# A change to a kernel

A Trainium2 kernel in raw Bass. Each change is traced through the code before it is run; then its result is given, and at the end why.

## The inputs

The reference program's inputs, by name, type and shape:

~~~text
x: float32 [128, 128, 128]
adj: int32 [128, 128, 128]
L0_gnn_W: float32 [128, 128]
L0_gnn_a_1: float32 [128, 1]
L0_gnn_a_2: float32 [128, 1]
L0_gnn_a_12: float32 [128, 128]
L0_gnn_W_1: float32 [128, 128]
L0_gnn_W_2: float32 [128, 128]
L0_ffn_W1: float32 [128, 512]
L0_ffn_b1: float32 [512]
L0_ffn_Wg: float32 [512, 8]
L0_ffn_bg: float32 [8]
L0_ffn_Wd: float32 [8, 512, 128]
L0_ffn_bd: float32 [8, 128]
~~~

## The kernel

This version passes the check below. Parts that the changes do not touch are left out, as marked.

~~~python
from contextlib import ExitStack
import concourse.bass as bass
from concourse import mybir
F32 = mybir.dt.float32
I32 = mybir.dt.int32
BF16 = mybir.dt.bfloat16
ALU = mybir.AluOpType
ACT = mybir.ActivationFunctionType
AX = mybir.AxisListType
QUAD = 32
P = 128
TPG = 4
RING = 4
SLOPE = 0.2
NEG = -9.0e15
OPEN = 1.0e30
EPS = 1e-5
ROW = 132
PROB, TOKEN, MEAN, RSTD = 128, 129, 130, 131
class Group:
    def __init__(self, n, ring):
        self.n, self.ring = n, ring % RING
        self.two = self.ring % 2
def slots(eng, emit, n_groups, depth, peeled):
    looped = (n_groups - peeled) // RING * RING
    for t in range(peeled):
        emit(Group(t, t))
    with eng.Fori(peeled // RING, (peeled + looped) // RING) as k:
        for j in range(RING):
            emit(Group(k * RING + j, j))
    for t in range(peeled + looped, n_groups + depth):
        emit(Group(t, t))
def back(t, by, n_groups):
    n = t.n - by
    if isinstance(n, int) and not 0 <= n < n_groups:
        return None
    return Group(n, t.ring - by)
def after(eng, sem, g, ago=0, per=1, last=None):
    n = (g.n - ago + 1) * per
    if isinstance(n, int):
        if n <= 0:
            return
        if last is not None:
            n = min(n, last * per)
    eng.wait_ge(sem, n)
def build(nc, x, adj, g_w, g_a1, g_a2, g_a12, g_w1, g_w2, f_w1, f_b1, f_wg, f_bg, f_wd, f_bd, rows, out):
    NB = x.shape[0]
    C = x.shape[2]
    HID = f_w1.shape[1]
    NE = f_wd.shape[0]
    NCH = HID // P
    NG = NB // TPG
    N = TPG * P
    TOKENS = NB * P
    REGION = TOKENS + P
    NT = TOKENS // P + NE
    NQ = NT // TPG
    DEPTH1, PEEL1 = 7, 12
    DEPTH2, PEEL2 = 3, 8
    ctx = ExitStack()
    with ctx:
        def sb(name, shape, dt=F32):
            return ctx.enter_context(nc.sbuf_tensor(name, shape, dt))
        def sem(name):
            return ctx.enter_context(nc.semaphore(name))
        w_sb, a12_sb = sb("w_sb", [P, C]), sb("a12_sb", [P, C])
        a_sb = sb("a_sb", [P, 2])
        wT, a12T, a12wT = sb("wT", [P, C]), sb("a12T", [P, C]), sb("a12wT", [P, C])
        pair = sb("pair", [P, C])
        uv = sb("uv", [P, 2])
        w1g, w2g = sb("w1g", [P, C]), sb("w2g", [P, C])
        w1f = sb("w1f", [P, HID])
        b1f = sb("b1f", [P, NCH])
        wg = sb("wg", [P, NCH, QUAD])
        pick = sb("pick", [P, NE])
        bg = sb("bg", [P, NE])
        wd = sb("wd", [P, NE * NCH * C])
        bd = sb("bd", [1, NE * C])
        ident = sb("ident", [P, P])
        ones_row = sb("ones_row", [1, P])
        before = sb("before", [P, P], BF16)
        ones_bf = sb("ones_bf", [P, P], BF16)
        ones_f = sb("ones_f", [P, P])
        half = sb("half", [P, TPG])
        first = sb("first", [P, NE])
        carry_i = sb("carry_i", [P, NE], I32)
        carry = sb("carry", [P, NE])
        region0 = sb("region0", [P, NE])
        part_f = sb("part_f", [P, 1])
        part_i = sb("part_i", [P, 1], I32)
        upto = sb("upto", [P, NE, NE])
        tile_i = sb("tile_i", [P, NT], I32)
        tile_no = sb("tile_no", [P, NT])
        padrow = sb("padrow", [P, ROW])
# ... lines 95 to 98 left out
        turn = sb("turn", [1, RING])
# ... lines 100 to 124 left out
        xn2 = sb("xn2", [P, 2, TPG, C])
        xT = sb("xT", [P, 2, N])
        hT = sb("hT", [P, 2, NCH, N])
# ... lines 128 to 141 left out
        cnti = sb("cnti", [P, NE], I32)
        cntj = sb("cntj", [P, NE], I32)
        ntile = sb("ntile", [P, NE])
        upn = sb("upn", [P, NE, NE])
# ... lines 146 to 148 left out
        tex = sb("tex", [P, NT])
        tst = sb("tst", [P, NT])
        trow = sb("trow", [P, NT])
        trow2 = sb("trow2", [P, NT])
        row_tab = sb("row_tab", [P, NT], I32)
        wd_tab = sb("wd_tab", [P, NT], I32)
        padf = sb("padf", [P, NE])
        padi = sb("padi", [P, NE], I32)
        crow = rowb
        cxn, cxT, chT = xn2, xT, hT
        cout = xb
        ctok = desti
        ps = ctx.enter_context(nc.psum_tensor("ps", [P, 8, 512], F32))
        B_TR, B_G, B_L, B_F2, B_SM, B_H, B_HID = 0, 1, 2, 3, 4, 5, 6
        B_Y = 2
        ps_v = ps[:, B_SM, 0:TPG]
        ps_gate = ps[:, B_SM, 64:64 + TPG * NE].rearrange("p (t e) -> p t e", e=NE)
        ps_rank = ps[:, B_SM, 128:128 + TPG * NE].rearrange("p (t e) -> p t e", e=NE)
        ps_tot = ps[:, B_SM, 192:192 + NE]
        def bank(b):
            return ps[:, b, :].rearrange("p (t c) -> p t c", t=TPG)
        w_loaded = sem("w_loaded")
        consts = sem("consts")
        setup_pe, setup_dve = sem("setup_pe"), sem("setup_dve")
        x_in = [sem(f"x_in{i}") for i in range(RING)]
        adj_in = [sem(f"adj_in{i}") for i in range(2)]
        names = ["stats", "var_eps", "rstd_ok", "fn_ok", "fT_ps", "fT_ok", "g_ps", "gT_ok", "f2_ps", "f2_ok", "vcol_ok",
                 "lg_ps", "relu_ok", "mask_ok", "masked", "leaky_ok", "nmax_ok", "probs", "rsum_ok", "probs_n", "pT_ps", "pT_ok",
                 "hout_ps", "expm", "elu_neg", "elu_pos", "x2_ok", "bn_ok", "bn2_ok",
                 "stats2", "var_eps2", "rstd2_ok", "xn_ok", "xT_ps", "xT_ok", "hid_ps", "hid_ok",
                 "gcol_ps", "gS_ok", "gate_ps", "gl_ok", "gmx_ok", "gd_ok", "gate_exp", "gs_ok", "prob_ok", "hit0", "hit1", "hmx_ok", "hot_ok",
                 "rank_ps", "pos_ok", "tok_ok", "tok_next", "carried", "pos_hot", "dest_ok", "desti_ok"]
        S = {n: sem(n) for n in names}
        sent = [sem(f"sent{i}") for i in range(2)]
        pads_sent = sem("pads_sent")
        pad0_sent = sem("pad0_sent")
        tab = sem("tab")
        pads_ready = sem("pads_ready")
        rows_in = [sem(f"rows_in{i}") for i in range(RING)]
        out_sent = [sem(f"out_sent{i}") for i in range(2)]
        C_ = {n: sem("c_" + n) for n in ["xn", "xT_ps", "xT", "hid_ps", "hid", "y_ps", "out", "turn", "ids"]}
        def hold(eng, *waits):
            waits = [w for w in waits if w]
            for s, n in waits:
                eng.wait_ge(s, n)
            if any(not isinstance(n, int) for _, n in waits):
                one = spare[:, used_spare[0]:used_spare[0] + 1]
                used_spare[0] += 1
                if eng.engine == mybir.EngineType.Pool:
                    nc.gpsimd.tensor_tensor(one, half[0:1, 0:1], half[0:1, 0:1], ALU.add)
                else:
                    nc.vector.memset(one, 0.0)
        def plain(eng, wait):
            if wait:
                eng.wait_ge(*wait)
        def of(sem_, g, ago=0, per=1):
            n = (g.n - ago + 1) * per
            return None if isinstance(n, int) and n <= 0 else (sem_, n)
        def landed(sem_, g, per, ago=0):
            if isinstance(g.n, int):
                n = ((g.n - g.two) // 2 + 1 - ago // 2) * 16 * per
                return (sem_, n) if n > 0 else None
            return (sem_, (g.n + (2 - g.two - ago)) * (8 * per))
# ... lines 212 to 214 left out
        out_rows = out.rearrange("b n c -> (b n) c")
        N_LOADS = 14
        @block.sync
        def _(sp):
            sp.wait_ge(consts, 28)
            for dst, src in ((w_sb[:], g_w), (a12_sb[:], g_a12), (a_sb[:, 0:1], g_a1), (a_sb[:, 1:2], g_a2),
                             (w1g[:], g_w1), (w2g[:], g_w2), (w1f[:], f_w1),
                             (b1f[:], f_b1.rearrange("(h p) -> p h", p=P)),
                             (wg[:, :, 0:NE], f_wg.rearrange("(h p) e -> p h e", p=P)),
                             (bg[0:1, :], f_bg.rearrange("(o e) -> o e", o=1)),
                             (bd[:], f_bd.rearrange("(o e) c -> o (e c)", o=1))):
                sp.dma_start(dst, src, allow_slow_non_contiguous=True).then_inc(w_loaded, 16)
            sp.dma_start(wd[:].rearrange("p (e h c) -> p e h c", e=NE, h=NCH),
                         f_wd.rearrange("e (h p) c -> p e h c", p=P)).then_inc(w_loaded, 16)
            def load(t):
                g = back(t, 0, NG)
                if g is None:
                    return
                after(sp, S["elu_pos"], g, RING)
                sp.dma_start(xb[:, g.ring], x_g[g.n] if isinstance(g.n, int) else
                             x_g[bass.ds(g.n, 1)].rearrange("o n t c -> (o n) t c")).then_inc(x_in[g.ring], 16)
                after(sp, S["mask_ok"], g, 2)
                sp.dma_start(adjb[:, g.two], adj_g[g.n] if isinstance(g.n, int) else
                             adj_g[bass.ds(g.n, 1)].rearrange("o n t c -> (o n) t c")).then_inc(adj_in[g.two], 16)
            slots(sp, load, NG, 0, PEEL1)
            for s in sent:
                sp.wait_ge(s, 16 * TPG * NG // 2)
            sp.wait_ge(pads_sent, 16 * NE)
            sp.wait_ge(pad0_sent, 16)
            sp.wait_ge(tab, 14)
            def load_rows(t):
                q = back(t, 0, NQ)
                if q is None:
                    return
                after(sp, C_["out"], q, RING)
                for b in range(TPG):
                    r = sp.value_load(row_tab[0:1, bass.ds(q.n * TPG + b, 1)], min_val=0, max_val=NE * REGION)
                    sp.dma_start(crow[:, q.ring, b, :], rows[bass.ds(r, P), :]).then_inc(rows_in[q.ring], 16)
            slots(sp, load_rows, NQ, 0, PEEL2)
            for i in range(2):
                sp.wait_ge(out_sent[i], 16 * TPG * NQ // 2)
        @block.gpsimd
        def _(pool):
            nc.gpsimd.memset(ident[:], 0.0).then_inc(consts, 1)
            nc.gpsimd.memset(before[:], 0.0).then_inc(consts, 1)
            nc.gpsimd.memset(ones_bf[:], 1.0).then_inc(consts, 1)
            nc.gpsimd.memset(ones_row[:], 1.0).then_inc(consts, 1)
            nc.gpsimd.memset(half[:], -0.5).then_inc(consts, 1)
            nc.gpsimd.memset(upto[:], 1.0).then_inc(consts, 1)
# ... lines 264 to 292 left out
            def power(t, by, stats, var_eps, ve_, var_of, out_of, done, used):
                g = back(t, by, NG)
                if g is None:
                    return
                hold(pool, of(S[stats], g))
                nc.gpsimd.tensor_scalar(ve_[:, g.two], var_of(g), EPS, None, ALU.add).then_inc(S[var_eps], 1)
                hold(pool, of(S[var_eps], g), of(S[used], g, 2))
                nc.gpsimd.tensor_tensor(out_of(g), ve_[:, g.two], half[:], ALU.pow).then_inc(S[done], 1)
            def add(t):
                g = back(t, 4, NG)
                if g is None:
                    return
                after(pool, S["elu_pos"], g)
                after(pool, S["elu_neg"], g)
                plain(pool, landed(sent[g.two], g, TPG, RING))
                nc.gpsimd.tensor_tensor(rowb[:, g.ring, :, 0:C], ex[:, g.two], rr[:, g.two],
                                        ALU.add).then_inc(S["x2_ok"], 1)
            def send(t):
                g = back(t, 7, NG)
                if g is None:
                    return
                hold(pool, of(S["x2_ok"], g), of(S["tok_next"], g, 1))
                nc.gpsimd.tensor_copy(rowb[:, g.ring, :, TOKEN].bitcast(I32), tok[:]).then_inc(S["tok_ok"], 1)
                hold(pool, of(S["tok_ok"], g))
                nc.gpsimd.tensor_scalar(tok[:], tok[:], float(N), None, ALU.add).then_inc(S["tok_next"], 1)
                hold(pool, of(S["desti_ok"], g), of(S["prob_ok"], g), of(S["rstd2_ok"], g),
                     landed(sent[g.two], g, TPG, 2))
                for b in range(TPG):
                    nc.gpsimd.indirect_dma_start(
                        rows[:, :], bass.IndirectOffsetOnAxis(desti[:, g.ring, b:b + 1], 0), rowb[:, g.ring, b, :], None,
                        bounds_check=NE * REGION - 1, oob_is_err=False).then_inc(sent[g.two], 16)
            def slot(t):
                add(t)
                send(t)
                power(t, 4, "stats2", "var_eps2", ve2, lambda g: rowb[:, g.ring, :, RSTD],
                      lambda g: rowb[:, g.ring, :, RSTD], "rstd2_ok", "xn_ok")
                power(t, 0, "stats", "var_eps", ve, lambda g: mv[:, g.two, :, 1],
                      lambda g: rstd[:, g.two], "rstd_ok", "fn_ok")
            slots(pool, slot, NG, DEPTH1, PEEL1)
            pool.wait_ge(pads_ready, 2)
            for e in range(NE):
                nc.gpsimd.indirect_dma_start(
                    rows[:, :], bass.IndirectOffsetOnAxis(padi[:, e:e + 1], 0), padrow[:], None,
                    bounds_check=NE * REGION - 1, oob_is_err=False).then_inc(pads_sent, 16)
            def send_out(t):
                q = back(t, 3, NQ)
                if q is None:
                    return
                plain(pool, of(C_["out"], q))
                plain(pool, of(C_["ids"], q))
                plain(pool, landed(out_sent[q.two], q, TPG, 2))
                nc.gpsimd.tensor_tensor(turn[:, q.ring:q.ring + 1], half[0:1, 0:1], half[0:1, 0:1],
                                        ALU.add).then_inc(C_["turn"], 1)
                for b in range(TPG):
                    nc.gpsimd.indirect_dma_start(
                        out_rows[:, :],
                        bass.IndirectOffsetOnAxis(ctok[:, q.ring, b:b + 1], 0),
                        cout[:, q.ring, b, :], None,
                        bounds_check=TOKENS - 1, oob_is_err=False).then_inc(out_sent[q.two], 16)
            slots(pool, send_out, NQ, DEPTH2, PEEL2)
        @block.tensor
        def _(pe):
            pe.wait_ge(consts, 28)
            pe.wait_ge(w_loaded, 16 * 12)
            nc.tensor.transpose(ps[:, 0, 0:P], w_sb[:], ident[:])
            nc.tensor.transpose(ps[:, 0, P:2 * P], a12_sb[:], ident[:]).then_inc(setup_pe, 1)
            pe.wait_ge(setup_dve, 2)
            nc.tensor.matmul(ps[:, 1, 0:C], a12T[:], wT[:], start=True, stop=True)
            nc.tensor.matmul(ps[:, 1, 256:258], wT[:], a_sb[:], start=True, stop=True)
            nc.tensor.matmul(ps[:, 1, 320:320 + NE], ones_row[:], bg[0:1, :], start=True, stop=True).then_inc(setup_pe, 1)
            pe.wait_ge(setup_dve, 5)
            nc.tensor.matmul(ps[:, 2, 0:C], wT[:], a12wT[:], start=True, stop=True).then_inc(setup_pe, 1)
            pe.wait_ge(setup_dve, 6)
            def t_fT(t):
# ... lines 367 to 376 left out
            def t_g(t):
                g = back(t, 1, NG)
                if g is None:
                    return
                after(pe, S["fT_ok"], g)
                after(pe, S["gT_ok"], g, 1)
                after(pe, S["gS_ok"], g, 5)
                nc.tensor.matmul(ps[:, B_G, :], pair[:], fT[:, g.ring], start=True, stop=True).then_inc(S["g_ps"], 1)
            def t_f2(t):
                g = back(t, 1, NG)
# ... lines 387 to 395 left out
            def t_lg(t):
                g = back(t, 2, NG)
                if g is None:
                    return
                after(pe, S["gT_ok"], g)
                after(pe, S["leaky_ok"], g, 1)
                for b in range(TPG):
                    m = nc.tensor.matmul(bank(B_L)[:, b, :], gT[:, g.two, b * P:(b + 1) * P],
                                         fT[:, g.ring, b * P:(b + 1) * P], start=True, stop=True)
                m.then_inc(S["lg_ps"], 1)
            def t_pT(t):
                g = back(t, 3, NG)
                if g is None:
                    return
                after(pe, S["probs_n"], g)
                after(pe, S["xT_ok"], g, 2)
                after(pe, S["fT_ok"], g, -2, last=NG)
                for b in range(TPG):
                    m = nc.tensor.transpose(bank(B_TR)[:, b, :], pr[:, g.two, b, :], ident[:])
                m.then_inc(S["pT_ps"], 1)
# ... lines 416 to 428 left out
            def t_xT(t):
                g = back(t, 5, NG)
                if g is None:
                    return
                after(pe, S["xn_ok"], g)
                after(pe, S["pT_ok"], g, -1, last=NG)
                after(pe, S["fT_ok"], g, -3, last=NG)
                for b in range(TPG):
                    m = nc.tensor.transpose(bank(B_TR)[:, b, :], xn2[:, g.two, b, :], ident[:])
                m.then_inc(S["xT_ps"], 1)
            def t_hid(t, chunks):
                g = back(t, 5, NG)
                if g is None:
                    return
                after(pe, S["xT_ok"], g)
                for h in chunks:
                    n = g.n * NCH + h - 1
                    if not (isinstance(n, int) and n <= 0):
                        pe.wait_ge(S["hid_ok"], n)
                    nc.tensor.matmul(ps[:, B_HID + h % 2, :], w1f[:, h * P:(h + 1) * P], xT[:, g.two],
                                     start=True, stop=True).then_inc(S["hid_ps"], 1)
            def t_gcol(t):
                g = back(t, 5, NG)
                if g is None:
                    return
                after(pe, S["hid_ok"], g, 0, NCH)
                after(pe, S["gT_ok"], g, -4, last=NG)
                after(pe, S["gS_ok"], g, 1)
                for h in range(NCH):
                    m = nc.tensor.matmul(ps[QUAD * h:QUAD * (h + 1), B_G, :], wg[:, h, :], hT[:, g.two, h, :],
                                         start=True, stop=True)
                m.then_inc(S["gcol_ps"], 1)
# ... lines 461 to 486 left out
            def slot(t):
# ... lines 488 to 494 left out
                t_g(t)
                t_hid(t, (2,))
                t_hout(t)
                t_hid(t, (3,))
                t_f2(t)
                t_rank(t)
                t_gcol(t)
            slots(pe, slot, NG, DEPTH1, PEEL1)
            pe.wait_ge(tab, 14)
            def c_xT(t):
                q = back(t, 0, NQ)
                if q is None:
                    return
                after(pe, C_["xn"], q)
                after(pe, C_["xT"], q, 1)
                for b in range(TPG):
                    m = nc.tensor.transpose(bank(B_TR)[:, b, :], cxn[:, q.two, b, :], ident[:])
                m.then_inc(C_["xT_ps"], 1)
            def c_hid(t, chunks):
                q = back(t, 1, NQ)
                if q is None:
                    return
                after(pe, C_["xT"], q)
                for h in chunks:
                    n = q.n * NCH + h - 1
                    if not (isinstance(n, int) and n <= 0):
                        pe.wait_ge(C_["hid"], n)
                    nc.tensor.matmul(ps[:, B_HID + h % 2, :], w1f[:, h * P:(h + 1) * P], cxT[:, q.two],
                                     start=True, stop=True).then_inc(C_["hid_ps"], 1)
            def c_y(t, tiles):
                q = back(t, 2, NQ)
                if q is None:
                    return
                after(pe, C_["hid"], q, 0, NCH)
                after(pe, C_["out"], q, 2)
                for b in tiles:
                    w = pe.value_load(wd_tab[0:1, bass.ds(q.n * TPG + b, 1)], min_val=0, max_val=NE - 1)
                    nc.tensor.matmul(bank(B_Y + q.two)[:, b, :], ones_row[:], bd[0:1, bass.ds(w * C, C)],
                                     start=True, stop=False)
                    for h in range(NCH):
                        m = nc.tensor.matmul(bank(B_Y + q.two)[:, b, :], chT[:, q.two, h, b * P:(b + 1) * P],
                                             wd[:, bass.ds(w * (NCH * C) + h * C, C)], start=False,
                                             stop=(h == NCH - 1))
                    m.then_inc(C_["y_ps"], 1)
            def slot_c(t):
                c_y(t, (0, 1))
                c_hid(t, (0, 1))
                c_xT(t)
                c_y(t, (2, 3))
                c_hid(t, (2, 3))
            slots(pe, slot_c, NQ, DEPTH2, PEEL2)
        @block.scalar
        def _(act):
            act.wait_ge(setup_dve, 6)
            def a_fT(t):
                g = back(t, 1, NG)
                if g is None:
                    return
                after(act, S["fT_ps"], g)
                after(act, S["hout_ps"], g, RING)
                nc.scalar.copy(fT[:, g.ring], ps[:, B_TR, :]).then_inc(S["fT_ok"], 1)
            def a_gT(t):
                g = back(t, 1, NG)
                if g is None:
                    return
                after(act, S["g_ps"], g)
                after(act, S["lg_ps"], g, 2)
                nc.scalar.activation(gT[:, g.two], ps[:, B_G, :], ACT.Identity, bias=uv[:, 0:1]).then_inc(S["gT_ok"], 1)
            def a_mask(t):
                g = back(t, 1, NG)
                if g is None:
                    return
                plain(act, landed(adj_in[g.two], g, 1))
                after(act, S["masked"], g, 2)
                nc.scalar.activation(maskb[:, g.two], adjb[:, g.two], ACT.Copy, bias=-OPEN,
                                     scale=2.0 * OPEN).then_inc(S["mask_ok"], 1)
            def a_pT(t):
                g = back(t, 3, NG)
                if g is None:
                    return
                after(act, S["pT_ps"], g)
                after(act, S["hout_ps"], g, 2)
                nc.scalar.copy(pT[:, g.two], ps[:, B_TR, :]).then_inc(S["pT_ok"], 1)
            def a_gS(t):
                g = back(t, 5, NG)
                if g is None:
                    return
                after(act, S["gcol_ps"], g)
                after(act, S["gate_ps"], g, 2)
                nc.scalar.copy(gS[:, g.two], ps[:, B_G, :]).then_inc(S["gS_ok"], 1)
            def a_relu(t):
                g = back(t, 2, NG)
# ... lines 587 to 595 left out
            def a_exp(t):
                g = back(t, 3, NG)
                if g is None:
                    return
                after(act, S["nmax_ok"], g)
                after(act, S["pT_ps"], g, 2)
                after(act, S["rsum_ok"], g, 2)
                for b in range(TPG):
                    nc.scalar.activation(pr[:, g.two, b, :], lg[:, g.two, b, :], ACT.Exp, bias=nmax[:, g.two, b:b + 1],
                                         accum_out=psumr[:, g.two, b:b + 1]).then_inc(S["probs"], 1)
            def a_expm(t):
                g = back(t, 4, NG)
                if g is None:
                    return
                after(act, S["hout_ps"], g)
                after(act, S["x2_ok"], g, 2)
                nc.scalar.activation(ex[:, g.two], bank(B_H), ACT.Exp).then_inc(S["expm"], 1)
            def a_xT(t):
                g = back(t, 5, NG)
                if g is None:
                    return
                after(act, S["xT_ps"], g)
                after(act, S["hid_ps"], g, 2, NCH)
                nc.scalar.copy(xT[:, g.two], ps[:, B_TR, :]).then_inc(S["xT_ok"], 1)
            def a_gelu(t, chunks):
                g = back(t, 5, NG)
                if g is None:
                    return
                after(act, S["gcol_ps"], g, 2)
                for h in chunks:
                    act.wait_ge(S["hid_ps"], g.n * NCH + (h + 1))
                    nc.scalar.activation(hT[:, g.two, h, :], ps[:, B_HID + h % 2, :], ACT.Gelu,
                                         bias=b1f[:, h:h + 1]).then_inc(S["hid_ok"], 1)
            def a_gate(t):
                g = back(t, 6, NG)
                if g is None:
                    return
                after(act, S["gd_ok"], g)
                after(act, S["gs_ok"], g, 2)
                nc.scalar.activation(ge[:, g.two], gd[:, g.two], ACT.Exp).then_inc(S["gate_exp"], 1)
            def slot(t):
# ... lines 637 to 641 left out
                a_fT(t)
                a_gelu(t, (0,))
                a_pT(t)
                a_gelu(t, (1,))
                a_gT(t)
                a_gelu(t, (2, 3))
                a_mask(t)
                a_gS(t)
            slots(act, slot, NG, DEPTH1, PEEL1)
            def c_gelu(t):
                q = back(t, 1, NQ)
                if q is None:
                    return
                after(act, C_["y_ps"], q, 2, TPG)
                for h in range(NCH):
                    act.wait_ge(C_["hid_ps"], q.n * NCH + (h + 1))
                    nc.scalar.activation(chT[:, q.two, h, :], ps[:, B_HID + h % 2, :], ACT.Gelu,
                                         bias=b1f[:, h:h + 1]).then_inc(C_["hid"], 1)
            slots(act, c_gelu, NQ, DEPTH2, PEEL2)
        @block.vector
        def _(dve):
            V = nc.vector
            dve.wait_ge(setup_pe, 1)
            V.tensor_copy(wT[:], ps[:, 0, 0:P]).then_inc(setup_dve, 1)
            V.tensor_copy(a12T[:], ps[:, 0, P:2 * P]).then_inc(setup_dve, 1)
            dve.wait_ge(setup_pe, 2)
            V.tensor_copy(a12wT[:], ps[:, 1, 0:C]).then_inc(setup_dve, 1)
            V.tensor_copy(uv[:], ps[:, 1, 256:258]).then_inc(setup_dve, 1)
            V.tensor_copy(bg[:], ps[:, 1, 320:320 + NE]).then_inc(setup_dve, 1)
            dve.wait_ge(setup_pe, 3)
            V.tensor_copy(pair[:], ps[:, 2, 0:C]).then_inc(setup_dve, 1)
            dve.wait_ge(consts, 28)
            dve.wait_ge(setup_dve, 6)
            def x_ready(g):
                if isinstance(g.n, int):
                    dve.wait_ge(x_in[g.ring], 16 * (g.n // RING + 1))
                else:
                    dve.wait_ge(x_in[g.ring], (g.n + (RING - g.ring)) * (16 // RING))
            def d_stats(t):
                g = back(t, 0, NG)
                if g is None:
                    return
                x_ready(g)
                after(dve, S["var_eps"], g, 2)
                for b in range(TPG):
                    m = V.bn_stats(bn[:, g.two, b, :], xb[:, g.ring, b, :])
                m.then_inc(S["bn_ok"], 1)
            def d_aggr(t):
                g = back(t, 0, NG)
                if g is None:
                    return
                hold(dve, of(S["bn_ok"], g))
                for b in range(TPG):
                    m = V.bn_aggr(mv[:, g.two, b, :], bn[:, g.two, b, :])
                m.then_inc(S["stats"], 1)
            def d_norm(t):
                g = back(t, 1, NG)
                if g is None:
                    return
                after(dve, S["rstd_ok"], g)
                after(dve, S["fT_ps"], g, 2)
                for b in range(TPG):
                    m = V.tensor_scalar(fn[:, g.two, b, :], xb[:, g.ring, b, :], mv[:, g.two, b, 0:1],
                                        rstd[:, g.two, b:b + 1], ALU.subtract, ALU.mult)
                m.then_inc(S["fn_ok"], 1)
            def d_f2(t):
                g = back(t, 1, NG)
                if g is None:
                    return
                after(dve, S["f2_ps"], g)
                after(dve, S["relu_ok"], g, 2)
                V.tensor_scalar(vcol[:, g.two], ps_v, 1.0 - SLOPE, None, ALU.mult).then_inc(S["vcol_ok"], 1)
                after(dve, S["hout_ps"], g, RING)
                V.tensor_copy(f2[:, g.ring], bank(B_F2)).then_inc(S["f2_ok"], 1)
            def d_leaky(t):
                g = back(t, 2, NG)
                if g is None:
                    return
                after(dve, S["relu_ok"], g)
                after(dve, S["probs"], g, 2, TPG)
                V.scalar_tensor_tensor(lg[:, g.two], bank(B_L), SLOPE, relu[:, g.two], ALU.mult,
                                       ALU.add).then_inc(S["leaky_ok"], 1)
            def d_mask(t):
                g = back(t, 2, NG)
                if g is None:
                    return
                after(dve, S["leaky_ok"], g)
                after(dve, S["mask_ok"], g)
                V.scalar_tensor_tensor(lg[:, g.two], maskb[:, g.two], NEG, lg[:, g.two], ALU.max,
                                       ALU.min).then_inc(S["masked"], 1)
            def d_max(t):
                g = back(t, 2, NG)
                if g is None:
                    return
                after(dve, S["masked"], g)
                after(dve, S["probs"], g, 2, TPG)
                V.tensor_reduce(nmax[:, g.two], lg[:, g.two], AX.X, ALU.max, negate=True).then_inc(S["nmax_ok"], 1)
            def d_probs(t):
                g = back(t, 3, NG)
                if g is None:
                    return
                after(dve, S["probs"], g, 0, TPG)
                V.reciprocal(rsum[:, g.two], psumr[:, g.two]).then_inc(S["rsum_ok"], 1)
            def d_probs_n(t):
                g = back(t, 3, NG)
                if g is None:
                    return
                after(dve, S["rsum_ok"], g)
                V.tensor_tensor(pr[:, g.two], pr[:, g.two], rsum[:, g.two].unsqueeze(2).to_broadcast([P, TPG, P]),
                                ALU.mult).then_inc(S["probs_n"], 1)
            def d_elu(t):
                g = back(t, 4, NG)
                if g is None:
                    return
                after(dve, S["hout_ps"], g)
                after(dve, S["x2_ok"], g, 2)
                after(dve, S["expm"], g)
                V.scalar_tensor_tensor(rr[:, g.two], bank(B_H), 0.0, xb[:, g.ring], ALU.max,
                                       ALU.add).then_inc(S["elu_pos"], 1)
                V.tensor_scalar(ex[:, g.two], ex[:, g.two], 1.0, -1.0, ALU.min, ALU.add).then_inc(S["elu_neg"], 1)
            def d_stats2(t):
                g = back(t, 4, NG)
                if g is None:
                    return
                after(dve, S["x2_ok"], g)
                for b in range(TPG):
                    m = V.bn_stats(bn2[:, g.two, b, :], rowb[:, g.ring, b, 0:C])
                m.then_inc(S["bn2_ok"], 1)
            def d_aggr2(t):
                g = back(t, 4, NG)
                if g is None:
                    return
                hold(dve, of(S["bn2_ok"], g), of(S["var_eps2"], g, 2))
                for b in range(TPG):
                    m = V.bn_aggr(rowb[:, g.ring, b, MEAN:MEAN + 2], bn2[:, g.two, b, :])
                m.then_inc(S["stats2"], 1)
            def d_norm2(t):
                g = back(t, 5, NG)
                if g is None:
                    return
                after(dve, S["rstd2_ok"], g)
                after(dve, S["xT_ps"], g, 2)
                for b in range(TPG):
                    m = V.tensor_scalar(xn2[:, g.two, b, :], rowb[:, g.ring, b, 0:C], rowb[:, g.ring, b, MEAN:MEAN + 1],
                                        rowb[:, g.ring, b, RSTD:RSTD + 1], ALU.subtract, ALU.mult)
                m.then_inc(S["xn_ok"], 1)
            def wide(v):
                return v.unsqueeze(2).to_broadcast([P, TPG, NE])
            def d_gate(t, k):
# ... lines 791 to 793 left out
                if k == 0:
                    after(dve, S["gate_ps"], g)
                    V.tensor_tensor(gl[:, g.two], ps_gate, bg[:].unsqueeze(1).to_broadcast([P, TPG, NE]),
                                    ALU.add).then_inc(S["gl_ok"], 1)
                if k == 1:
                    after(dve, S["gl_ok"], g)
                    V.tensor_reduce(gmx[:, g.two], gl[:, g.two], AX.X, ALU.max).then_inc(S["gmx_ok"], 1)
                if k == 2:
                    after(dve, S["gmx_ok"], g)
                    after(dve, S["gate_exp"], g, 2)
                    V.tensor_tensor(gd[:, g.two], gl[:, g.two], wide(gmx[:, g.two]), ALU.subtract).then_inc(S["gd_ok"], 1)
                    V.tensor_tensor(hit[:, g.two], gl[:, g.two], wide(gmx[:, g.two]), ALU.is_equal).then_inc(S["hit0"], 1)
                if k == 3:
                    after(dve, S["hit0"], g)
                    V.tensor_tensor(hit[:, g.two], hit[:, g.two], first[:].unsqueeze(1).to_broadcast([P, TPG, NE]),
                                    ALU.mult).then_inc(S["hit1"], 1)
                if k == 4:
                    after(dve, S["hit1"], g)
# ... lines 812 to 817 left out
            def d_prob(t, k):
                g = back(t, 6, NG)
                if g is None:
                    return
                if k == 0:
                    after(dve, S["gate_exp"], g)
                    V.tensor_reduce(gs[:, g.two], ge[:, g.two], AX.X, ALU.add).then_inc(S["gs_ok"], 1)
                if k == 1:
                    after(dve, S["gs_ok"], g)
                    V.reciprocal(rowb[:, g.ring, :, PROB], gs[:, g.two]).then_inc(S["prob_ok"], 1)
            def d_route(t, k):
                g = back(t, 6, NG)
                if g is None:
                    return
                if k == 0:
                    after(dve, S["rank_ps"], g)
                    after(dve, S["carried"], g, 1)
                    V.tensor_tensor(pos[:, g.two], ps_rank, carry[:].unsqueeze(1).to_broadcast([P, TPG, NE]),
                                    ALU.add).then_inc(S["pos_ok"], 1)
                if k == 1:
                    after(dve, S["pos_ok"], g)
                    V.tensor_tensor(carry[:], ps_tot, carry[:], ALU.add).then_inc(S["carried"], 1)
                    V.tensor_tensor(pos2[:, g.two], pos[:, g.two], hot[:, g.two], ALU.mult).then_inc(S["pos_hot"], 1)
                if k == 2:
                    after(dve, S["pos_hot"], g)
                    V.tensor_reduce(dest[:, g.two], pos2[:, g.two], AX.X, ALU.add).then_inc(S["dest_ok"], 1)
                if k == 3:
                    after(dve, S["dest_ok"], g)
# ... lines 846 to 874 left out
            def step(ins):
                done[0] += 1
                ins.then_inc(tab, 1)
                dve.wait_ge(tab, done[0])
            dve.wait_ge(S["carried"], NG)
            V.tensor_scalar(padf[:], carry[:], part_f[:, 0:1], None, ALU.add).then_inc(pads_ready, 1)
            dve.wait_ge(pads_ready, 1)
            V.tensor_copy(padi[:], padf[:]).then_inc(pads_ready, 1)
# ... lines 883 to 894 left out
            step(V.scalar_tensor_tensor(trow2[:], tex[:], float(REGION // P), trow[:], ALU.mult, ALU.add))
            step(V.tensor_scalar(row_tab[:], trow2[:], float(P), float(NE * REGION), ALU.mult, ALU.min))
            step(V.tensor_scalar(wd_tab[:], tex[:], float(NE - 1), None, ALU.min))
            def c_norm(t):
                q = back(t, 0, NQ)
                if q is None:
                    return
                if isinstance(q.n, int):
                    dve.wait_ge(rows_in[q.ring], 16 * TPG * (q.n // RING + 1))
                else:
                    dve.wait_ge(rows_in[q.ring], (q.n + (RING - q.ring)) * (16 * TPG // RING))
                after(dve, C_["xT_ps"], q, 2)
                for b in range(TPG):
                    m = V.tensor_scalar(cxn[:, q.two, b, :], crow[:, q.ring, b, 0:C], crow[:, q.ring, b, MEAN:MEAN + 1],
                                        crow[:, q.ring, b, RSTD:RSTD + 1], ALU.subtract, ALU.mult)
                m.then_inc(C_["xn"], 1)
            def c_xT(t):
                q = back(t, 0, NQ)
                if q is None:
                    return
                after(dve, C_["xT_ps"], q)
                after(dve, C_["hid_ps"], q, 2, NCH)
                V.tensor_copy(cxT[:, q.two], ps[:, B_TR, :]).then_inc(C_["xT"], 1)
            def c_out(t):
                q = back(t, 2, NQ)
                if q is None:
                    return
                plain(dve, landed(out_sent[q.two], q, TPG, RING))
                plain(dve, of(C_["turn"], q, RING))
                after(dve, C_["y_ps"], q, 0, TPG)
                V.tensor_copy(ctok[:, q.ring], crow[:, q.ring, :, TOKEN].bitcast(I32)).then_inc(C_["ids"], 1)
                for b in range(TPG):
                    m = V.scalar_tensor_tensor(cout[:, q.ring, b, :], bank(B_Y + q.two)[:, b, :],
                                               crow[:, q.ring, b, PROB:PROB + 1], crow[:, q.ring, b, 0:C],
                                               ALU.mult, ALU.add)
                m.then_inc(C_["out"], 1)
            def slot_c(t):
                c_norm(t)
                c_xT(t)
                c_out(t)
            slots(dve, slot_c, NQ, DEPTH2, PEEL2)
INPUTS = ["x", "adj", "L0_gnn_W", "L0_gnn_a_1", "L0_gnn_a_2", "L0_gnn_a_12", "L0_gnn_W_1", "L0_gnn_W_2",
          "L0_ffn_W1", "L0_ffn_b1", "L0_ffn_Wg", "L0_ffn_bg", "L0_ffn_Wd", "L0_ffn_bd"]
def kernel(**inputs):
    import numpy as np
    import concourse.bacc as bacc
    from concourse.bass_utils import run_bass_kernel_spmd
    nc = bacc.Bacc("TRN2", target_bir_lowering=False, num_devices=1)
    arrays, args = {}, []
    for name in INPUTS:
        a = np.ascontiguousarray(inputs[name])
        arrays[name] = a
        args.append(nc.dram_tensor(name, a.shape, mybir.dt.from_np(a.dtype), kind="ExternalInput").ap())
    nb, n, _ = inputs["x"].shape
    ne = inputs["L0_ffn_Wd"].shape[0]
    rows = nc.dram_tensor("rows", (ne * (nb * n + P) + P, ROW), F32).ap()
    out = nc.dram_tensor("out", inputs["x"].shape, F32, kind="ExternalOutput").ap()
# ... lines 952 to 954 left out
~~~

## The check

Each version is built for the chip and then run in the instruction-level simulator with its race detector on. The run must end, and the outputs must be finite and agree with the reference within bounds. A version can fail by a data race, a semaphore race, a deadlock, NaN or inf, wrong values, a read of memory that it has not written, or a refusal by the build. The simulator fills memory that was never written with NaN and refuses most reads of bytes that still belong to an earlier tile. The race detector takes semaphore waits and drains, with what follows from them, as order. Queue order serves between TensorE's matmuls and transposes, except in the row-tile case below; on another engine it does not order a compute instruction's write after an earlier compute instruction's read, whatever the distance. It also counts as data races, when nothing orders them, two engines on one PSUM bank and 32-partition quadrant, reads included; two matmuls from different row tiles of one tiling mode into one bank and quadrant; and two Pool instructions in which different Q7 cores both read or both write the same 16 partitions, the cores being counted from each operand's start partition. A wait on an engine's compute instruction covers its earlier compute instructions. Most reads of SBUF or PSUM bytes last written under another tensor's name are refused, padding included.

## Change 1, to the kernel above

~~~diff
--- before.py
+++ after.py
@@ -4,6 +4,7 @@
 F32 = mybir.dt.float32
 I32 = mybir.dt.int32
 BF16 = mybir.dt.bfloat16
+F32R = mybir.dt.float32r
 ALU = mybir.AluOpType
 ACT = mybir.ActivationFunctionType
 AX = mybir.AxisListType
@@ -56,7 +57,7 @@
     NT = TOKENS // P + NE
     NQ = NT // TPG
     DEPTH1, PEEL1 = 7, 12
-    DEPTH2, PEEL2 = 3, 8
+    DEPTH2, PEEL2 = 4, 8
     ctx = ExitStack()
     with ctx:
         def sb(name, shape, dt=F32):
@@ -70,12 +71,17 @@
         uv = sb("uv", [P, 2])
         w1g, w2g = sb("w1g", [P, C]), sb("w2g", [P, C])
         w1f = sb("w1f", [P, HID])
+        w1_hi, w1_lo = sb("w1_hi", [P, HID], F32R), sb("w1_lo", [P, HID], F32R)
         b1f = sb("b1f", [P, NCH])
         wg = sb("wg", [P, NCH, QUAD])
         pick = sb("pick", [P, NE])
         bg = sb("bg", [P, NE])
         wd = sb("wd", [P, NE * NCH * C])
-        bd = sb("bd", [1, NE * C])
+        bd = sb("bd", [3, NE * C])
+        bd_rest = sb("bd_rest", [3, NE * C])
+        bd_hi, bd_mid = sb("bd_hi", [3, NE * C], BF16), sb("bd_mid", [3, NE * C], BF16)
+        bd_low, bd_some = sb("bd_low", [3, NE * C], BF16), sb("bd_some", [3, NE * C], BF16)
+        bd3 = sb("bd3", [3, NE * C], BF16)
         ident = sb("ident", [P, P])
         ones_row = sb("ones_row", [1, P])
         before = sb("before", [P, P], BF16)
@@ -155,7 +161,8 @@
         padf = sb("padf", [P, NE])
         padi = sb("padi", [P, NE], I32)
         crow = rowb
-        cxn, cxT, chT = xn2, xT, hT
+        cxn, chT = xn2, hT
+        cx_hi, cx_lo = sb("cx_hi", [P, 2, N], F32R), sb("cx_lo", [P, 2, N], F32R)
         cout = xb
         ctok = desti
         ps = ctx.enter_context(nc.psum_tensor("ps", [P, 8, 512], F32))
@@ -167,7 +174,8 @@
         ps_tot = ps[:, B_SM, 192:192 + NE]
         def bank(b):
             return ps[:, b, :].rearrange("p (t c) -> p t c", t=TPG)
-        w_loaded = sem("w_loaded")
+        w_loaded, bd_loaded, wd_loaded = sem("w_loaded"), sem("bd_loaded"), sem("wd_loaded")
+        parts = sem("parts")
         consts = sem("consts")
         setup_pe, setup_dve = sem("setup_pe"), sem("setup_dve")
         x_in = [sem(f"x_in{i}") for i in range(RING)]
@@ -186,7 +194,7 @@
         pads_ready = sem("pads_ready")
         rows_in = [sem(f"rows_in{i}") for i in range(RING)]
         out_sent = [sem(f"out_sent{i}") for i in range(2)]
-        C_ = {n: sem("c_" + n) for n in ["xn", "xT_ps", "xT", "hid_ps", "hid", "y_ps", "out", "turn", "ids"]}
+        C_ = {n: sem("c_" + n) for n in ["xn", "xT_ps", "x_hi", "x_lo", "hid_ps", "hid", "y_ps", "out", "turn", "ids"]}
         def hold(eng, *waits):
             waits = [w for w in waits if w]
             for s, n in waits:
@@ -221,11 +229,10 @@
                              (w1g[:], g_w1), (w2g[:], g_w2), (w1f[:], f_w1),
                              (b1f[:], f_b1.rearrange("(h p) -> p h", p=P)),
                              (wg[:, :, 0:NE], f_wg.rearrange("(h p) e -> p h e", p=P)),
-                             (bg[0:1, :], f_bg.rearrange("(o e) -> o e", o=1)),
-                             (bd[:], f_bd.rearrange("(o e) c -> o (e c)", o=1))):
+                             (bg[0:1, :], f_bg.rearrange("(o e) -> o e", o=1))):
                 sp.dma_start(dst, src, allow_slow_non_contiguous=True).then_inc(w_loaded, 16)
-            sp.dma_start(wd[:].rearrange("p (e h c) -> p e h c", e=NE, h=NCH),
-                         f_wd.rearrange("e (h p) c -> p e h c", p=P)).then_inc(w_loaded, 16)
+            for k in range(3):
+                sp.dma_start(bd[k:k + 1, :], f_bd.rearrange("(o e) c -> o (e c)", o=1)).then_inc(bd_loaded, 16)
             def load(t):
                 g = back(t, 0, NG)
                 if g is None:
@@ -236,6 +243,9 @@
                 after(sp, S["mask_ok"], g, 2)
                 sp.dma_start(adjb[:, g.two], adj_g[g.n] if isinstance(g.n, int) else
                              adj_g[bass.ds(g.n, 1)].rearrange("o n t c -> (o n) t c")).then_inc(adj_in[g.two], 16)
+                if isinstance(g.n, int) and g.n == 1:
+                    sp.dma_start(wd[:].rearrange("p (e h c) -> p e h c", e=NE, h=NCH),
+                                 f_wd.rearrange("e (h p) c -> p e h c", p=P)).then_inc(wd_loaded, 16)
             slots(sp, load, NG, 0, PEEL1)
             for s in sent:
                 sp.wait_ge(s, 16 * TPG * NG // 2)
@@ -335,7 +345,7 @@
                     rows[:, :], bass.IndirectOffsetOnAxis(padi[:, e:e + 1], 0), padrow[:], None,
                     bounds_check=NE * REGION - 1, oob_is_err=False).then_inc(pads_sent, 16)
             def send_out(t):
-                q = back(t, 3, NQ)
+                q = back(t, 4, NQ)
                 if q is None:
                     return
                 plain(pool, of(C_["out"], q))
@@ -353,7 +363,7 @@
         @block.tensor
         def _(pe):
             pe.wait_ge(consts, 28)
-            pe.wait_ge(w_loaded, 16 * 12)
+            pe.wait_ge(w_loaded, 16 * 10)
             nc.tensor.transpose(ps[:, 0, 0:P], w_sb[:], ident[:])
             nc.tensor.transpose(ps[:, 0, P:2 * P], a12_sb[:], ident[:]).then_inc(setup_pe, 1)
             pe.wait_ge(setup_dve, 2)
@@ -501,47 +511,62 @@
                 t_gcol(t)
             slots(pe, slot, NG, DEPTH1, PEEL1)
             pe.wait_ge(tab, 14)
+            pe.wait_ge(wd_loaded, 16)
+            pe.wait_ge(parts, 9)
             def c_xT(t):
-                q = back(t, 0, NQ)
+                q = back(t, 1, NQ)
                 if q is None:
                     return
                 after(pe, C_["xn"], q)
-                after(pe, C_["xT"], q, 1)
+                after(pe, C_["x_lo"], q, 1)
                 for b in range(TPG):
                     m = nc.tensor.transpose(bank(B_TR)[:, b, :], cxn[:, q.two, b, :], ident[:])
                 m.then_inc(C_["xT_ps"], 1)
-            def c_hid(t, chunks):
-                q = back(t, 1, NQ)
-                if q is None:
-                    return
-                after(pe, C_["xT"], q)
-                for h in chunks:
-                    n = q.n * NCH + h - 1
-                    if not (isinstance(n, int) and n <= 0):
-                        pe.wait_ge(C_["hid"], n)
-                    nc.tensor.matmul(ps[:, B_HID + h % 2, :], w1f[:, h * P:(h + 1) * P], cxT[:, q.two],
-                                     start=True, stop=True).then_inc(C_["hid_ps"], 1)
-            def c_y(t, tiles):
+            def c_hid(t, h):
                 q = back(t, 2, NQ)
                 if q is None:
                     return
+                after(pe, C_["x_hi"], q)
+                after(pe, C_["x_lo"], q)
+                n = q.n * NCH + h - 1
+                if not (isinstance(n, int) and n <= 0):
+                    pe.wait_ge(C_["hid"], n)
+                w_hi, w_lo = w1_hi[:, h * P:(h + 1) * P], w1_lo[:, h * P:(h + 1) * P]
+                nc.tensor.matmul(ps[:, B_HID + h % 2, :], w_hi, cx_hi[:, q.two], start=True, stop=False)
+                nc.tensor.matmul(ps[:, B_HID + h % 2, :], w_lo, cx_hi[:, q.two], start=False, stop=False)
+                nc.tensor.matmul(ps[:, B_HID + h % 2, :], w_hi, cx_lo[:, q.two], start=False,
+                                 stop=True).then_inc(C_["hid_ps"], 1)
+            def c_experts(t):
+                q = back(t, 3, NQ)
+                if q is None:
+                    return
+                return [pe.value_load(wd_tab[0:1, bass.ds(q.n * TPG + b, 1)], min_val=0, max_val=NE - 1)
+                        for b in range(TPG)]
+            def c_y(t, experts, b):
+                q = back(t, 3, NQ)
+                if q is None:
+                    return
+                w = experts[b]
                 after(pe, C_["hid"], q, 0, NCH)
                 after(pe, C_["out"], q, 2)
-                for b in tiles:
-                    w = pe.value_load(wd_tab[0:1, bass.ds(q.n * TPG + b, 1)], min_val=0, max_val=NE - 1)
-                    nc.tensor.matmul(bank(B_Y + q.two)[:, b, :], ones_row[:], bd[0:1, bass.ds(w * C, C)],
-                                     start=True, stop=False)
-                    for h in range(NCH):
-                        m = nc.tensor.matmul(bank(B_Y + q.two)[:, b, :], chT[:, q.two, h, b * P:(b + 1) * P],
-                                             wd[:, bass.ds(w * (NCH * C) + h * C, C)], start=False,
-                                             stop=(h == NCH - 1))
-                    m.then_inc(C_["y_ps"], 1)
+                nc.tensor.matmul(bank(B_Y + q.two)[:, b, :], ones_bf[0:3, :], bd3[:, bass.ds(w * C, C)],
+                                 start=True, stop=False)
+                for h in range(NCH):
+                    m = nc.tensor.matmul(bank(B_Y + q.two)[:, b, :], chT[:, q.two, h, b * P:(b + 1) * P],
+                                         wd[:, bass.ds(w * (NCH * C) + h * C, C)], start=False,
+                                         stop=(h == NCH - 1))
+                m.then_inc(C_["y_ps"], 1)
             def slot_c(t):
-                c_y(t, (0, 1))
-                c_hid(t, (0, 1))
+                experts = c_experts(t)
+                c_hid(t, 0)
+                c_y(t, experts, 0)
+                c_hid(t, 1)
                 c_xT(t)
-                c_y(t, (2, 3))
-                c_hid(t, (2, 3))
+                c_y(t, experts, 1)
+                c_hid(t, 2)
+                c_y(t, experts, 2)
+                c_hid(t, 3)
+                c_y(t, experts, 3)
             slots(pe, slot_c, NQ, DEPTH2, PEEL2)
         @block.scalar
         def _(act):
@@ -648,19 +673,50 @@
                 a_mask(t)
                 a_gS(t)
             slots(act, slot, NG, DEPTH1, PEEL1)
-            def c_gelu(t):
+            def c_hi(t):
                 q = back(t, 1, NQ)
                 if q is None:
                     return
+                after(act, C_["xT_ps"], q)
+                after(act, C_["x_lo"], q, 2)
+                after(act, C_["hid_ps"], q, 2, NCH)
+                nc.scalar.copy(cx_hi[:, q.two], ps[:, B_TR, :]).then_inc(C_["x_hi"], 1)
+            def c_gelu(t, chunks):
+                q = back(t, 2, NQ)
+                if q is None:
+                    return
                 after(act, C_["y_ps"], q, 2, TPG)
-                for h in range(NCH):
+                for h in chunks:
                     act.wait_ge(C_["hid_ps"], q.n * NCH + (h + 1))
                     nc.scalar.activation(chT[:, q.two, h, :], ps[:, B_HID + h % 2, :], ACT.Gelu,
                                          bias=b1f[:, h:h + 1]).then_inc(C_["hid"], 1)
-            slots(act, c_gelu, NQ, DEPTH2, PEEL2)
+            def slot_c(t):
+                c_gelu(t, (0, 1))
+                c_hi(t)
+                c_gelu(t, (2, 3))
+            slots(act, slot_c, NQ, DEPTH2, PEEL2)
         @block.vector
         def _(dve):
             V = nc.vector
+            dve.wait_ge(consts, 28)
+            dve.wait_ge(bd_loaded, 16 * 3)
+            V.tensor_copy(bd_hi[:], bd[:]).then_inc(parts, 1)
+            dve.wait_ge(parts, 1)
+            V.tensor_tensor(bd_rest[:], bd[:], bd_hi[:], ALU.subtract).then_inc(parts, 1)
+            V.tensor_scalar(bd_some[:], bd_hi[:], ident[0:3, 0:1], None, ALU.mult).then_inc(parts, 1)
+            dve.wait_ge(parts, 2)
+            V.tensor_copy(bd_mid[:], bd_rest[:]).then_inc(parts, 1)
+            dve.wait_ge(parts, 4)
+            V.tensor_tensor(bd_low[:], bd_rest[:], bd_mid[:], ALU.subtract).then_inc(parts, 1)
+            V.scalar_tensor_tensor(bd_some[:], bd_mid[:], ident[0:3, 1:2], bd_some[:], ALU.mult,
+                                   ALU.add).then_inc(parts, 1)
+            dve.wait_ge(parts, 6)
+            V.scalar_tensor_tensor(bd3[:], bd_low[:], ident[0:3, 2:3], bd_some[:], ALU.mult,
+                                   ALU.add).then_inc(parts, 1)
+            dve.wait_ge(w_loaded, 16 * 10)
+            V.tensor_copy(w1_hi[:], w1f[:]).then_inc(parts, 1)
+            dve.wait_ge(parts, 8)
+            V.tensor_tensor(w1_lo[:], w1f[:], w1_hi[:].bitcast(F32), ALU.subtract).then_inc(parts, 1)
             dve.wait_ge(setup_pe, 1)
             V.tensor_copy(wT[:], ps[:, 0, 0:P]).then_inc(setup_dve, 1)
             V.tensor_copy(a12T[:], ps[:, 0, P:2 * P]).then_inc(setup_dve, 1)
@@ -908,21 +964,23 @@
                     m = V.tensor_scalar(cxn[:, q.two, b, :], crow[:, q.ring, b, 0:C], crow[:, q.ring, b, MEAN:MEAN + 1],
                                         crow[:, q.ring, b, RSTD:RSTD + 1], ALU.subtract, ALU.mult)
                 m.then_inc(C_["xn"], 1)
-            def c_xT(t):
-                q = back(t, 0, NQ)
+            def c_lo(t):
+                q = back(t, 1, NQ)
                 if q is None:
                     return
                 after(dve, C_["xT_ps"], q)
+                after(dve, C_["x_hi"], q)
                 after(dve, C_["hid_ps"], q, 2, NCH)
-                V.tensor_copy(cxT[:, q.two], ps[:, B_TR, :]).then_inc(C_["xT"], 1)
+                V.tensor_tensor(cx_lo[:, q.two], ps[:, B_TR, :], cx_hi[:, q.two].bitcast(F32),
+                                ALU.subtract).then_inc(C_["x_lo"], 1)
             def c_out(t):
-                q = back(t, 2, NQ)
+                q = back(t, 3, NQ)
                 if q is None:
                     return
                 plain(dve, landed(out_sent[q.two], q, TPG, RING))
                 plain(dve, of(C_["turn"], q, RING))
+                V.tensor_copy(ctok[:, q.ring], crow[:, q.ring, :, TOKEN].bitcast(I32)).then_inc(C_["ids"], 1)
                 after(dve, C_["y_ps"], q, 0, TPG)
-                V.tensor_copy(ctok[:, q.ring], crow[:, q.ring, :, TOKEN].bitcast(I32)).then_inc(C_["ids"], 1)
                 for b in range(TPG):
                     m = V.scalar_tensor_tensor(cout[:, q.ring, b, :], bank(B_Y + q.two)[:, b, :],
                                                crow[:, q.ring, b, PROB:PROB + 1], crow[:, q.ring, b, 0:C],
@@ -930,7 +988,7 @@
                 m.then_inc(C_["out"], 1)
             def slot_c(t):
                 c_norm(t)
-                c_xT(t)
+                c_lo(t)
                 c_out(t)
             slots(dve, slot_c, NQ, DEPTH2, PEEL2)
 INPUTS = ["x", "adj", "L0_gnn_W", "L0_gnn_a_1", "L0_gnn_a_2", "L0_gnn_a_12", "L0_gnn_W_1", "L0_gnn_W_2",
~~~

### Trace

1. The hunks, in order:
   - `F32R` is added; `DEPTH2` goes from 3 to 4.
   - New `w1_hi`, `w1_lo`, `bd_rest`, `bd_hi`, `bd_mid`, `bd_low`, `bd_some`, `bd3`. `bd` gets 3 rows.
   - `cxT` becomes `cx_hi`, `cx_lo`.
   - Semaphores `bd_loaded`, `wd_loaded`, `parts`, `x_hi`, `x_lo` come in; `c_xT` goes.
   - SP: `bd` is loaded three times; `wd` moves into `load` at group 1.
   - Pool: `send_out` goes back 4.
   - PE: waits 160; `c_xT` back 1, `c_hid` back 2 with three F32R matmuls into banks 6 and 7, `c_y` back 3 in banks 2 and 3 with a K=3 bf16 bias.
   - ACT: `c_hi` is new, and `c_gelu` goes back 2, split in pairs.
   - DVE: a prologue, `c_lo` in place of `c_xT`, `c_out` back 3, `ctok` written before the `y_ps` wait.

2. Load counts. The list now holds w_sb, a12_sb, two a_sb columns, w1g, w2g, w1f, b1f, wg and bg: 10 DMAs, 160. PE and DVE wait `16 * 10`, the total. `bd_loaded` gets 3 × 16 = 48 and DVE waits 48. `wd` is issued only where `isinstance(g.n, int) and g.n == 1`. That is peeled trip 1 of 12, once; tail trips have larger n. PE waits `wd_loaded` 16 before phase 2, and `c_y` is its only printed reader.

3. Could the prologue on DVE hang? It needs `consts` 28 and the loads. SP itself waits `consts` 28 before any load, and the old setup needed those loads, so no `consts` increment depends on DVE setup. No cycle.

4. `parts` by hand: bd_hi 1, bd_rest 2, bd_some 3, bd_mid 4, bd_low 5, second bd_some 6, bd3 7, w1_hi 8, w1_lo 9.
   - bd_rest reads bd_hi after wait 1; bd_mid reads bd_rest after wait 2.
   - bd_low and the second bd_some read bd_mid and the first bd_some after wait 4.
   - bd3 reads both after wait 6; w1_lo reads w1_hi after wait 8.
   
   All increments come from one FIFO queue, so each value names its instructions. The Trainium skill's VectorE page says a same-engine read-after-write needs a semaphore; each has one. PE waits 9.

5. Is bd3 the right value? `ident[0:3, 0:1]` is 1 only on partition 0, so row 0 keeps hi. Column 1 adds mid on row 1, and column 2 adds low on row 2. Ones over K=3 sum hi + mid + low, which is bd to about fp32. All three rows of `bd` are written, so no NaN meets a zero. `ones_bf` is filled by Pool under `consts`. Both operands are bf16 starting at partition 0, the row position of the old K=1 operand, and later matmuls in that group have `start=False`.

6. Hidden layer values: w_hi·x_hi + w_lo·x_hi + w_hi·x_lo drops only lo·lo. Both parts are written as F32R by DVE or ACT, and the subtractions bitcast hi back to F32. `c_lo` has one PSUM input and one SBUF input. The F32R output is four bytes wide and goes to SBUF. Only the third matmul increments `hid_ps`; PE completes matmuls in order.

7. Bank 0 in phase 2. PE `c_xT(q)` waits `x_lo` ≥ q. `c_lo(q-1)` waits `x_hi` ≥ q first, so that `x_lo` shows both the ACT and DVE reads finished. ACT and DVE do not overlap on the bank: DVE waits `x_hi` for q, and ACT's next read needs `xT_ps` q+2, which PE raises only after `x_lo` q+1.

8. Reuse of cx_hi and cx_lo, q=5: `c_hi` waits `x_lo` ≥ 4 and `hid_ps` ≥ 16, so group 3's DVE read and matmuls are over. `c_lo` waits `hid_ps` ≥ 16 as well. PE reads after `x_hi` ≥ 6 and `x_lo` ≥ 6. Groups 0 and 1 use new names nothing else wrote.

9. Banks 6 and 7: chunk h of q waits `hid` ≥ 4q+h-1. For q=5, h=0 that is 19, the gelu of chunk 2 of group 4 on the same bank. For h=2 it is 21, chunk 0 of group 5. For q=0, the phase 1 gelu reads were closed by `t_gcol` waiting `hid_ok` 4·NG on PE. `chT` reuse waits `y_ps` ≥ 4(q-1).

10. Can the interleaving lock? Take slot t=8:
    - PE: hid(6,0), y(5,0), hid(6,1), xT(7), y(5,1), hid(6,2), y(5,2), hid(6,3), y(5,3).
    - hid(6,0) needs hi/lo of 6, from slot 7. y(5) needs `hid` 24, from ACT slot 7, and `out` ≥ 4, from DVE slot 6.
    - xT(7) needs `xn` 8 from DVE slot 7, and `x_lo` 7, also slot 7. hid(6,2) needs `hid` 25, the first gelu of ACT slot 8, which needs `y_ps` 20, from PE slot 7.
    - ACT: gelu(6;0,1) precedes hi(7), as PE's hid(6,1) precedes xT(7).
    - DVE: norm(8), lo(7), out(5). norm(8) needs rows 8, for which SP waits `out` 5, group 4's output in DVE slot 7.
    
    out(5) waits y(5,3), which needs nothing later on DVE. Every edge points backward.

11. First and last trips: slot 0 runs only norm(0). At slot 1 PE transposes 0 and ACT and DVE split it. At slot 3 y(0) and out(0) run; at slot 4 Pool sends 0. The tail ends at `NQ + 4 - 1`, where back 4 gives NQ-1, so all groups drain. In the loop the smallest n is 4 for Pool: `landed` ago 2 gives (4+2-0-2)·32 = 128, two even groups sent. Ring `j - 4` modulo 4 is right.

12. `ctok` moved before `y_ps`. Is the phase 1 use of `desti` over? `c_norm(q)` waited `rows_in`; SP issued those loads after both `sent` totals, so the indirect DMAs had landed. For q≥4, `out_sent` for q-4 and `turn` are waited first. The data was covered by `rows_in`. Pool still waits `ids` and `out`, and `crow` is refilled only after `out`, which follows `ids` on DVE. That closes it.

13. `c_experts` keeps four register values live over one slot; `wd_tab` is covered by `tab` 14. If q is None, `c_y` returns before indexing. Four values are a modest number. Each y tile's group finishes before the next `start=True` in its bank; the interleaved matmuls go to banks 0, 6 and 7.

14. Space: the F32R tensors add 12 KiB. With `NE` = 8 the bd family adds 14 KiB. The total cannot be formed from the printed lines, but the visible buffers leave ample room under 208 KiB. The removed `cxT` alias frees nothing that phase 2 needs.

15. Weighing: no fault was found. The riskiest new access is the double read of bank 0 by ACT and DVE, closed by `after(dve, C_["x_hi"], q)` and `after(pe, C_["x_lo"], q, 1)`. What remains open is whether the build accepts the F32R operands and the bf16 bias beside fp32 matmuls. No rule stated by the Trainium skill forbids them. The forecast is a pass.

Verdict before the run: it passes the check (chance of passing: 83 in 100).

### Result

The version passed the check.

## Why change 1 passed

A near version failed with a data race:

~~~text
PsumBankConflict: PSUM bank conflict (core 0): DVE READ(ps) and the earlier PE WRITE(ps) both use PSUM bank 2, partitions 0-31, and nothing orders them: the earlier instruction is PE instruction #1934 and engine DVE is only synchronized with PE instructions through #1922.
Prior Instruction I-3770 :  PE Matmult out=[dt.float32@ps_set+1152:[[4096, 128], [1, 128]]] in=[dt.float32@wd_set:R[PE_tmp_3768][[4096, 128], [1, 128]], dt.float32@hT_set+1664:[[4096, 128], [1, 128]]] start_tensor_calc=False stop_tensor_calc=True tile_size=(128, 128) tile_position=(0, 0)  update:S[c_y_ps]++1
[cut]
~~~

From that version to this one:

~~~diff
--- before.py
+++ after.py
@@ -974,25 +974,21 @@
                 V.tensor_tensor(cx_lo[:, q.two], ps[:, B_TR, :], cx_hi[:, q.two].bitcast(F32),
                                 ALU.subtract).then_inc(C_["x_lo"], 1)
-            def c_out(t, b):
+            def c_out(t):
                 q = back(t, 3, NQ)
                 if q is None:
                     return
-                if b == 0:
-                    plain(dve, landed(out_sent[q.two], q, TPG, RING))
-                    plain(dve, of(C_["turn"], q, RING))
-                    V.tensor_copy(ctok[:, q.ring], crow[:, q.ring, :, TOKEN].bitcast(I32)).then_inc(C_["ids"], 1)
-                n = q.n * TPG + (b + 1)
-                dve.wait_ge(C_["y_ps"], n)
-                m = V.scalar_tensor_tensor(cout[:, q.ring, b, :], bank(B_Y + q.two)[:, b, :],
-                                           crow[:, q.ring, b, PROB:PROB + 1], crow[:, q.ring, b, 0:C],
-                                           ALU.mult, ALU.add)
-                if b == TPG - 1:
-                    m.then_inc(C_["out"], 1)
+                plain(dve, landed(out_sent[q.two], q, TPG, RING))
+                plain(dve, of(C_["turn"], q, RING))
+                V.tensor_copy(ctok[:, q.ring], crow[:, q.ring, :, TOKEN].bitcast(I32)).then_inc(C_["ids"], 1)
+                after(dve, C_["y_ps"], q, 0, TPG)
+                for b in range(TPG):
+                    m = V.scalar_tensor_tensor(cout[:, q.ring, b, :], bank(B_Y + q.two)[:, b, :],
+                                               crow[:, q.ring, b, PROB:PROB + 1], crow[:, q.ring, b, 0:C],
+                                               ALU.mult, ALU.add)
+                m.then_inc(C_["out"], 1)
             def slot_c(t):
                 c_norm(t)
-                c_out(t, 0)
                 c_lo(t)
-                for b in range(1, TPG):
-                    c_out(t, b)
+                c_out(t)
             slots(dve, slot_c, NQ, DEPTH2, PEEL2)
 INPUTS = ["x", "adj", "L0_gnn_W", "L0_gnn_a_1", "L0_gnn_a_2", "L0_gnn_a_12", "L0_gnn_W_1", "L0_gnn_W_2",
~~~

The easiest place to break is the down-projection bank. PE fills four tiles of `bank(B_Y + q.two)` with `c_hid` and `c_xT` work between them, and DVE reads that bank in `c_out`. `after(dve, C_["y_ps"], q, 0, TPG)` waits for 4(q+1), so DVE starts only when all four tiles of q are done. In the other direction, `after(pe, C_["out"], q, 2)` keeps group q off the bank until group q-2 is read; q+1 uses the other bank.

The near version waited `n = q.n * TPG + (b + 1)`, enough for tile b alone. Its message names a PE write at `ps_set+1152`, which is 1024 + 128: bank 2, tile 1. The `hT_set+1664` operand is 3·512 + 128, chunk 3 of that tile. From the end of tile 0 to the end of tile 1, `slot_c` issues 3 hidden matmuls, 4 transposes and 5 down-projection matmuls: 12, the distance from #1922 to #1934. So DVE likely read tile 0, released by its own count, while tile 1 was written.

Different columns do not help. The check and the Trainium skill's PSUM page both count two engines on one bank and 32-partition quadrant as a collision. Bank 0 is kept apart by the `x_hi` and `x_lo` waits.

The trace in hindsight. The forecast was right, but the trace missed the tightest place. Step 10 notes that out(5) waits y(5,3) only as a deadlock edge; no step tests DVE reading bank 2 or 3 against PE's next tile, and step 15 names bank 0 as riskiest.

Step 11 is false in "slot 0 runs only norm(0)": SP's slot 0 also runs `load_rows(0)`, whose `back` is 0. The other counts recompute, among them 19, 21, 25 and 128.

Steps 3 and 5 lean on left-out lines for the `consts` producers and the ones of `ident`; step 14's ample room was a guess. The pass settles for the build and simulator that space suffices and that the F32R operands and bf16 bias are accepted. A chip run is not run.

To carry over. When PE work is interleaved between tiles that share one PSUM bank and 32-partition quadrant, check that the reader on another engine waits for the last tile written to that bank, not only for the tile it reads, or that PE waits for the reader before it writes the next tile.
